# A change to a kernel

A Trainium2 kernel in Tile. Each change is traced through the code before it is run; then its result is given, and at the end why.

## The inputs

The reference program's inputs, by name, type and shape:

~~~text
x: float32 [4, 64, 64, 128]
L0_conv_cv1_w: float32 [64, 64]
L0_conv_cv1_g: float32 [64]
L0_conv_cv1_b: float32 [64]
L0_conv_in_proj_w: float32 [256, 64]
L0_conv_dw_w: float32 [3, 3, 1, 128]
L0_conv_dw_b: float32 [128]
L0_conv_x_proj_w: float32 [4, 36, 128]
L0_conv_dt_w: float32 [4, 128, 4]
L0_conv_dt_b: float32 [4, 128]
L0_conv_A_logs: float32 [512, 16]
L0_conv_Ds: float32 [512]
L0_conv_ln_g: float32 [128]
L0_conv_ln_b: float32 [128]
L0_conv_out_proj_w: float32 [64, 128]
L0_conv_cv2_w: float32 [64, 64]
L0_conv_cv2_g: float32 [64]
L0_conv_cv2_b: float32 [64]
L0_conv_bn0_g: float32 [64]
L0_conv_bn0_b: float32 [64]
L0_conv_c1_w: float32 [3, 3, 64, 64]
L0_conv_c1_b: float32 [64]
L0_conv_bn1_g: float32 [64]
L0_conv_bn1_b: float32 [64]
L0_conv_c2_w: float32 [3, 3, 64, 64]
L0_conv_c2_b: float32 [64]
L0_conv_bn2_g: float32 [64]
L0_conv_bn2_b: float32 [64]
L0_conv_c3_w: float32 [64, 64]
L0_conv_c3_b: float32 [64]
L0_conv_cv_w: float32 [64, 64]
L0_conv_cv_g: float32 [64]
L0_conv_cv_b: float32 [64]
L0_conv_cv3_w: float32 [128, 128]
L0_conv_cv3_g: float32 [128]
L0_conv_cv3_b: float32 [128]
L1_conv_ln1_w: float32 [128]
L1_conv_ln1_b: float32 [128]
L1_conv_in_proj_w: float32 [128, 512]
L1_conv_conv_w: float32 [256, 1, 3, 3]
L1_conv_conv_b: float32 [256]
L1_conv_x_proj_w: float32 [4, 40, 256]
L1_conv_dt_w: float32 [4, 256, 8]
L1_conv_dt_b: float32 [4, 256]
L1_conv_A_log: float32 [1024, 16]
L1_conv_Ds: float32 [1024]
L1_conv_onorm_w: float32 [256]
L1_conv_onorm_b: float32 [256]
L1_conv_out_proj_w: float32 [256, 128]
L1_conv_ln2_w: float32 [128]
L1_conv_ln2_b: float32 [128]
L1_conv_fc1_w: float32 [128, 512]
L1_conv_fc1_b: float32 [512]
L1_conv_fc2_w: float32 [512, 128]
L1_conv_fc2_b: float32 [128]
L2_conv_ln1_w: float32 [128]
L2_conv_ln1_b: float32 [128]
L2_conv_ln2_w: float32 [128]
L2_conv_ln2_b: float32 [128]
L2_conv_rel_pos: float32 [9, 8]
L2_conv_d_w1: float32 [392, 128]
L2_conv_d_b1: float32 [128]
L2_conv_d_w2: float32 [128, 1]
L2_conv_d_b2: float32 [1]
L2_conv_r_w1: float32 [392, 128]
L2_conv_r_b1: float32 [128]
L2_conv_r_w2: float32 [128, 1]
L2_conv_r_b2: float32 [1]
L2_conv_v_w: float32 [128, 128]
L2_conv_v_b: float32 [128]
L2_conv_o_w: float32 [128, 128]
L2_conv_o_b: float32 [128]
L2_conv_eml_gamma: float32 [1]
L2_conv_eml_lam: float32 [1]
L2_conv_eml_bias: float32 [1]
L3_conv_qkv_w: float32 [128, 384]
L3_conv_qkv_b: float32 [384]
L3_conv_proj_w: float32 [128, 128]
L3_conv_proj_b: float32 [128]
L3_conv_rpb: float32 [4, 13, 13]
L3_conv_g1_w: float32 [128, 64]
L3_conv_g1_b: float32 [64]
L3_conv_g2_w: float32 [64, 1]
L3_conv_g2_b: float32 [1]
~~~

## The kernel

This version passes the check below. Parts that the changes do not touch are left out, as marked.

~~~python
from contextlib import ExitStack
import numpy as np
import concourse.bass as bass
import concourse.tile as tile
from concourse import mybir
from concourse.masks import make_identity
F32 = mybir.dt.float32
BF16 = mybir.dt.bfloat16
AF = mybir.ActivationFunctionType
ALU = mybir.AluOpType
AX = mybir.AxisListType
PSUM = bass.MemoryType.PSUM
DRAM = bass.MemoryType.DRAM
P = 128
H = 64
HW = 64
L = HW * HW
T = 512
NCH = L // T
ROWS = T // HW
NS = 16
ND = 4
NG = 16
TS = 1024
HALVES = TS // T
NSTEP = L // TS
EPS = 1e-5
NEG = -1e30
RANKS = (4, 8)
TILES = (1, 2)
def image(t):
    return t.rearrange("p (r w) -> p r w", w=HW)
def chunk(c):
    return slice(c * T, (c + 1) * T)
# ... lines 35 to 42 stand in the diff
            nc.sync.dma_start(out=spread, in_=d_spread)
            nc.vector.tensor_copy(self.spread, spread)
        self.ident = pool.tile([P, P], F32, name="ident")
# ... lines 46 to 59 stand in the diff
    def __init__(self, engine, plan, kind):
        self.engine, self.plan, self.kind = engine, plan, kind
    def __getattr__(self, name):
        call = getattr(self.engine, name)
        kind = self.kind
        def counted(*args, **kw):
            out = kw.get("out", args[0] if args else None)
            if kind == "PE":
# ... lines 68 to 72 left out
                    us += 1.3
            else:
                us = (1.0e-3 if name.startswith("tensor_scalar") else 2.3e-3) * columns(out)
            self.plan.enter(kind, us)
            return call(*args, **kw)
        return counted
def columns(t):
    return int(np.prod(t.shape[1:]))
# ... lines 81 to 89 stand in the diff
        self.at = dict(PE=0.0, ACT=0.0, POOL=0.0)
        self.now, self.done = 0.0, 0.0
        self.posted, self.running = [], False
        self.tensor = Counted(nc.tensor, self, "PE")
        self.scalar = Counted(nc.scalar, self, "ACT")
        self.gpsimd = Counted(nc.gpsimd, self, "POOL")
        self.vector, self.sync = nc.vector, nc.sync
    def enter(self, kind, us):
        self.done = self.at[kind] = max(self.at[kind], self.done) + us
    def start(self):
        self.at = dict(PE=0.0, ACT=0.0, POOL=0.0)
# ... lines 101 to 106 left out
    def flush(self, *chains):
        posted, self.posted, held = self.posted, [], set()
        for chain, due, issue in posted:
            if chain in chains or due <= self.now and chain not in held:
                issue()
            else:
                held.add(chain)
                self.posted.append((chain, due, issue))
    def slot(self, u, sums):
        at = self.at
        self.now = u * UNIT
        self.flush()
        at["PE"] = max(at["PE"], self.now) + 1.1
        at["ACT"] = max(at["ACT"], at["PE"]) + 1.1
        at["POOL"] = max(at["POOL"], self.now - 1.2) + 2.4
        at["PE"] += sums
class Lane:
    def __init__(self, plan, gen):
        self.plan, self.gen = plan, gen
        self.next, self.ready, self.count = "", 0.0, 0
    def fits(self, more=0.0):
        plan = self.plan
        for what in self.next.split():
            if what == "SP":
                return self.ready <= plan.now
            kind = "ACT" if what == "TAB" else what
            start = max(plan.at[kind], self.ready)
            if start + USUAL[what] > plan.now + UNIT + SLACK[kind] + more:
                return False
        return True
    def step(self):
        plan = self.plan
        plan.done = max(self.ready, plan.now)
        try:
            self.next = next(self.gen)
        except StopIteration:
            return False
        self.ready = plan.done
        self.count += 1
        if isinstance(self.next, tuple):
            self.next, landed = self.next
            self.ready = max(self.ready, landed)
        return True
class ScanWeights:
    def __init__(self, tc, pool, layer, d_xp, d_dtw, d_av):
# ... lines 152 to 162 stand in the diff
        self.a = av[:, 0:n]
        nc.scalar.activation(self.a, self.a, AF.Exp)
        nc.vector.tensor_scalar_mul(self.a, self.a, -1.0)
        self.dtb = av[:, n : n + ND * nct].rearrange("p (k t) -> p k t", k=ND)
# ... lines 167 to 176 stand in the diff
        ]
NU = ND * NSTEP * NG
AHEAD = 22
class Scans:
    def __init__(self, tc, C, pool, psum, dram, tasks, plan):
        self.tc, self.nc, self.C, self.plan = tc, tc.nc, C, plan
        self.pool, self.psum, self.dram, self.tasks = pool, psum, dram, tasks
        self.live, self.later = {}, []
# ... lines 185 to 188 left out
    def view(t, k, c, part, parts):
        n = TS // parts
        at = c * TS + part * n
        if k % 2 == 0:
            return image(t[:, at : at + n])
        return t.rearrange("p (h w) -> p w h", w=HW)[:, at // HW : (at + n) // HW, :]
    def tile(self, name, bufs, tag=None, shape=(P, TS), dtype=F32):
        return self.pool.tile(list(shape), dtype, name=name, tag=tag or name, bufs=bufs)
    def bank(self):
        return self.psum.tile([P, T], F32, name="mp", tag="mp", bufs=1)
    def fetch(self, t):
# ... lines 200 to 205 stand in the diff
                cols = slice(c * TS, (c + 1) * TS)
                self.nc.sync.dma_start(out=xc[:, cols], in_=t.xcd[i][:, cols])
                yield
    def prepare(self, t, step):
        nc, W, half, post = self.plan, t.W, self.half, self.plan.post
        begin = self.plan.now
        k, c = t.steps[step]
        R = W.rank
        rows = R + 2 * NS
        xd = self.tile("xd", 1, shape=(P, T))
        if t.first is None:
            xdd = t.xdd[step] = self.dram.tile(
                [rows, TS], F32, name="xdd", tag=f"xdd{W.layer}", bufs=(4, 2 * len(t.steps))[W.layer]
            )
            ps = self.bank()
            for ti in range(W.nct):
                for i in range(HALVES):
                    nc.tensor.matmul(
                        image(ps[i * H : (i + 1) * H, :]),
                        W.xp[:, ti, k, :],
                        self.view(t.xc[ti], k, c, i, HALVES),
# ... lines 227 to 233 stand in the diff
                    nc.sync.dma_start(out=xdd[:, half(i)], in_=xd[i * H : i * H + rows, :])
            post("prep", store_xd)
            ready = max(self.plan.done, self.plan.now) + LANDING
            yield "PE"
        else:
            xdd, ready = t.first.xdd[step], begin
            for i in range(HALVES):
                nc.sync.dma_start(out=xd[i * H : i * H + R, :], in_=xdd[0:R, half(i)])
            yield "PE", self.plan.now + LANDING
        out = t.prepared[step] = {}
# ... lines 244 to 249 left out
        bias = W.dtb[:, k, t.ct : t.ct + 1]
        delta, low = self.tile("delta", 1), self.tile("low", 1)
        for i in range(HALVES):
            ps = self.bank()
            nc.tensor.matmul(
                ps,
                W.dtw[i * H : i * H + R, k, t.ct * P : (t.ct + 1) * P],
                xd[i * H : i * H + R, :],
# ... lines 258 to 261 left out
            nc.scalar.activation(low[:, half(i)], ps, AF.Abs, bias=bias)
            nc.scalar.activation(delta[:, half(i)], ps, AF.Relu, bias=bias)
            yield "PE" if i + 1 < HALVES else "ACT"
        nc.scalar.activation(low, low, AF.Exp, scale=-1.0)
        yield "ACT"
        nc.scalar.activation(low, low, AF.Ln, bias=1.0)
        yield "POOL"
        nc.gpsimd.tensor_add(delta, delta, low)
        yield "ACT POOL"
        parts = self.tile("parts", 1, shape=(P, 3, TS), dtype=BF16)
# ... lines 272 to 277 stand in the diff
        yield "ACT"
        nc.scalar.copy(parts[:, 1, :], delta)
        yield "POOL"
        nc.gpsimd.tensor_sub(parts[:, 2, :], delta, parts[:, 1, :])
        def own(part, j):
            if j == part == 0:
                out["delta"] = self.tile("dp", 2, shape=(96, 4, TS), dtype=BF16)
            nc.sync.dma_start(
                out=out["delta"][32 * part : 32 * part + 32, j, :], in_=parts[32 * j : 32 * j + 32, part, :]
            )
        for i in range(12):
            j, part = divmod(i, 3)
            post("rep", lambda part=part, j=j: own(part, j), begin + (9 + 0.7 * i) * UNIT)
        yield ""
    def unit(self, u):
        n, i = divmod(u, NU)
        step, g = divmod(i, NG)
        jj, j = divmod(g, 4)
        t = self.tasks[n]
        return t, step, jj, j, 4 * j + jj
# ... lines 298 to 304 stand in the diff
        t, step, jj, j, g = self.unit(u)
        dbu = self.live["dbu", u] = self.tile("dbu", 3)
        self.nc.gpsimd.tensor_mul(dbu, self.live.pop(("dub", u)), t.prepared[step]["B"])
    def decay(self, u):
        t, step, jj, j, g = self.unit(u)
        dp = t.prepared[step]["delta"]
        da = self.live["da", u] = self.psum.tile([P, TS], F32, name="da", tag="da", bufs=2)
        for i in range(HALVES):
            cols = self.half(i)
            self.nc.tensor.matmul(da[:, cols], self.C.spread[:, jj, :], dp[:, j, cols], start=True, stop=True)
        at = (t.steps[step][0] * t.W.nct + t.ct) * NG + g
        self.nc.scalar.activation(da, da, AF.Exp, scale=t.W.a[:, at : at + 1])
    def scan(self, u):
        nc = self.nc
        t, step, jj, j, g = self.unit(u)
        back = t.steps[step][0] >= 2
        way = slice(None, None, -1) if back else slice(None)
        if g == 0:
            t.states[step] = self.tile("state", 2, shape=(P, NG))
        da, dbu = self.live.pop(("da", u)), self.live.pop(("dbu", u))
        nc.vector.tensor_tensor_scan(
# ... lines 326 to 328 left out
            0.0 if step % NSTEP == 0 else t.states[step - 1][:, g : g + 1],
# ... lines 330 to 332 left out
        if step % NSTEP < NSTEP - 1:
            end = 0 if back else TS - 1
            nc.vector.tensor_copy(t.states[step][:, g : g + 1], da[:, end : end + 1])
        hc = self.live["hc", u] = self.tile("hc", 6)
        nc.vector.tensor_mul(hc, da, t.prepared[step]["C"])
    def sum_so_far(self, u, i):
        t, step, jj, j, g = self.unit(u)
        k, c = t.steps[step]
        if i == 0:
            self.live["yps"] = self.psum.tile([P, TS], F32, name="yps", tag="yps", bufs=1)
        if k == 0:
            if step == 0 and i == 0:
                t.skip = self.tile("skip", 1, shape=(P, P))
                self.nc.vector.tensor_scalar_mul(t.skip, self.C.ident, t.W.dsum[:, t.ct : t.ct + 1])
            lhs, rhs = t.skip, t.xc[t.ct]
        else:
            lhs, rhs = self.C.ident, t.y
        out = image(self.live["yps"][:, self.half(i)])
        self.nc.tensor.matmul(out, lhs, self.view(rhs, k, c, i, HALVES), start=True, stop=False)
    def add_up(self, u, i):
        for v in range(u - 3, u + 1):
            t, step, jj, j, g = self.unit(v)
# ... lines 355 to 361 stand in the diff
            )
            if i == HALVES - 1:
                del self.live["hc", v]
    def keep(self, u):
        nc = self.nc
        t, step, jj, j, g = self.unit(u)
        if g != NG - 1:
            return
        k, c = t.steps[step]
        if step == 0:
            t.y = self.pool.tile([P, L], F32, name="y", tag="y", bufs=1)
        nc.scalar.copy(self.view(t.y, k, c, 0, 1), image(self.live.pop("yps")))
        if step == len(t.steps) - 1:
            for c in range(NSTEP):
                cols = slice(c * TS, (c + 1) * TS)
                self.later.append(lambda t=t, cols=cols: nc.sync.dma_start(out=t.yd[:, cols], in_=t.y[:, cols]))
# ... lines 378 to 390 stand in the diff
                self.keep(u - 2)
            if 0 <= u + 3 < total:
                self.times_b(u + 3)
            if 0 <= u + 2 < total:
                self.decay(u + 2)
            if u >= 0 and u % NG in (2, 3):
                self.sum_so_far(u, u % NG - 2)
            if u >= 0 and u % 4 == 3:
                self.add_up(u, 0)
            if u > 0 and u % 4 == 0:
                self.add_up(u - 1, 1)
            self.plan.slot(u, (1.6 if u % 4 in (0, 3) else 0.0) + (2.1 if u % NG in (2, 3) else 0.0))
            ahead, rest = divmod(u + AHEAD, NG)
            if rest == 0:
                while pieces.step():
                    pass
# ... lines 407 to 418 stand in the diff
            if u >= 0:
                n, i = divmod(u, NU)
# ... lines 421 to 428 stand in the diff
            self.later.pop(0)()
class Side:
    def __init__(self, tc, C, pool, psum, dram, x_in, d0, d1, plan):
        self.tc, self.nc, self.C = tc, plan, C
        self.storing, self.free = set(), {}
        self.pool, self.psum, self.dram = pool, psum, dram
        nc = self.nc
        self.fold = self.tile("fold", shape=(P, 32))
        nc.vector.tensor_copy(self.fold, C.ident[:, 0:32])
        for i in range(1, 4):
            nc.vector.tensor_add(self.fold, self.fold, C.ident[:, 32 * i : 32 * i + 32])
# ... lines 440 to 455 left out
        for i in range(2):
            bias, g, b = (v[:, 4 + 3 * i + j : 5 + 3 * i + j] for j in range(3))
            nc.vector.scalar_tensor_tensor(self.cb[:, i : i + 1], bias, g, b, ALU.mult, ALU.add)
# ... lines 459 to 467 left out
        ps = self.bank()
# ... lines 469 to 474 left out
        ps = self.bank()
# ... lines 476 to 484 left out
        for b in range(nb):
            for layer in range(2):
                for ct in range(TILES[layer]):
                    key = layer, b, ct
                    self.xcd[key] = dram.tile([P, L], F32, name=f"xcd{layer}{b}{ct}")
                    self.yd[key] = dram.tile([P, L], F32, name=f"yd{layer}{b}{ct}")
                    self.xid[key] = dram.tile([P, L], F32, name=f"xid{layer}{b}{ct}")
                    self.szd[key] = dram.tile([P, L], F32, name=f"szd{layer}{b}{ct}")
            self.catd[b] = dram.tile([H, L], F32, name=f"catd{b}")
            self.ld[b] = [dram.tile([H, L], F32, name=f"ld{b}{i}") for i in range(2)]
    def tile(self, name, tag=None, shape=(P, T), bufs=1):
        if (tag or name) in self.storing:
            self.flush()
        return self.pool.tile(list(shape), F32, name=name, tag=tag or name, bufs=bufs)
    def bank(self):
        return self.psum.tile([P, T], F32, name="ms", tag="ms", bufs=1)
    def store(self, tag, out, in_):
        self.storing.add(tag)
        if self.nc.running:
            self.free[tag] = max(self.nc.done, self.nc.now) + LANDING
        self.nc.post("side", lambda: self.nc.sync.dma_start(out=out, in_=in_))
    def flush(self):
        self.nc.flush("side")
        self.storing.clear()
    def when(self, hint, tag):
        return hint, self.free.get(tag, 0.0)
    def weights(self, src):
        self.flush()
# ... lines 513 to 519 left out
    def fetch(self, name, src):
        t = self.tile(name, bufs=2)
        self.nc.sync.dma_start(out=t, in_=src)
        self.landed = self.nc.now + LANDING
        return t
# ... lines 525 to 527 left out
    def tap(self, ps, lhs, pad, row, dx, **kw):
        out, at = slice(max(1 - dx, 0), min(HW + 1 - dx, HW)), slice(max(dx - 1, 0), min(HW - 1 + dx, HW))
        self.nc.tensor.matmul(image(ps)[:, :, out], lhs, pad[:, row : row + ROWS, at], **kw)
    def rows(self, pad, part, src, first, count):
        nc = self.nc
        a, b = max(first, 0), min(first + count, HW)
        if a > first:
            nc.gpsimd.memset(pad[part, 0 : a - first, :], 0.0)
        if b < first + count:
            nc.gpsimd.memset(pad[part, b - first : count, :], 0.0)
        nc.sync.dma_start(out=pad[part, a - first : b - first, :], in_=image(src)[:, a:b, :])
    def halves(self, load):
        tiles = []
        def start(n):
            pad = self.tile("pad", shape=(P, HW // 2 + 2, HW), bufs=2)
            load(pad, n)
            tiles.append((pad, self.nc.now + ROWS_LANDING))
        start(0)
        return tiles, start
    def depthwise(self, w, bias, src, dst):
        nc, n = self.nc, 32
        yield "SP POOL"
        self.flush()
# ... lines 551 to 556 left out
        def load(pad, m):
            i, half = divmod(m, 2)
            for dy in range(3):
                self.rows(pad, slice(dy * n, (dy + 1) * n), src[i * n : (i + 1) * n], half * HW // 2 + dy - 1, HW // 2)
        tiles, start = self.halves(load)
        for m in range(8):
            i, half = divmod(m, 2)
# ... lines 564 to 576 left out
            self.act(o, ps, AF.Silu, bias=bias[:, i : i + 1])
            self.store("o", self.across(dst, i * n, n, 4 * half), o)
    def conv(self, w, src):
        lo, hi = slice(0, H), slice(H, P)
        yield "SP"
        self.flush()
        def load(pad, half):
            self.rows(pad, hi, src, half * HW // 2 - 1, HW // 2 + 2)
            self.rows(pad, lo, src, half * HW // 2, HW // 2)
        tiles, start = self.halves(load)
# ... lines 587 to 600 left out
    def centered(self, xs, i):
        C, ps = self.C, self.bank()
        if len(xs) == 1:
            self.nc.tensor.matmul(ps, C.cen128, xs[0], start=True, stop=True)
        else:
            for n, x in enumerate(xs):
                self.nc.tensor.matmul(ps, C.cen256 if n == i else C.neg256, x, start=n == 0, stop=n == 1)
        return ps
    def norm(self, xs, out, then):
        nc, C = self.nc, self.C
        ds, sqs = [], []
        for i in range(len(xs)):
            ps = self.centered(xs, i)
# ... lines 614 to 617 left out
            if len(xs) == 1:
                sq = self.tile("sq")
                nc.scalar.activation(sq, ps, AF.Square)
                sqs.append(sq)
            yield "ACT" if i + 1 == len(xs) > 1 else "PE"
        if len(xs) > 1:
            for x, d in zip(xs, ds):
                nc.scalar.activation(x, d, AF.Square)
                sqs.append(x)
            yield "PE"
# ... lines 628 to 638 stand in the diff
            nc.gpsimd.tensor_mul(d, d, rs)
            out.append(d)
            yield then if d is ds[-1] else "POOL"
    def pre0(self, b):
        nc = self.nc
        wt = self.weights(self.d0a[:, 0 : 3 * P])
        cv12, inp = wt[:, 0:P], wt[0:H, P : 3 * P]
        lo, hi = slice(0, H), slice(H, P)
        x = self.fetch("x", self.x0[b, :, chunk(0)])
        for c in range(NCH):
# ... lines 649 to 651 left out
            if c + 1 < NCH:
                x = self.fetch("x", self.x0[b, :, chunk(c + 1)])
            yield self.when("TAB", "d0")
            rl = self.tile("d0")
            self.act(rl, ps, AF.Silu, scale=self.cv12g, bias=self.cv12b)
            yield "PE POOL"
            l = self.tile("sq")
# ... lines 659 to 665 left out
            self.store("sq", self.ld[b][0][:, chunk(c)], l[hi])
# ... lines 667 to 674 left out
    def convs(self, b):
# ... lines 676 to 678 left out
        c3, cw = wt[:, 0:H], wt[:, H:].rearrange("p (n t c) -> p n t c", n=2, t=6)
        lo, hi = slice(0, H), slice(H, P)
        for i in range(2):
            for item in self.conv(cw[:, i], self.ld[b][i]):
# ... lines 683 to 687 left out
                nc.scalar.activation(l, ps, AF.Relu, scale=self.bn12g[i], bias=self.cb[:, i : i + 1])
                if i == 0:
                    self.store("d0", self.across(self.ld[b][1], 0, H, c), l)
# ... lines 691 to 698 left out
                nc.scalar.activation(o, ps, AF.Relu, bias=self.c3b)
                self.store("o", self.across(self.catd[b], 0, H, c), o)
                yield "PE"
    def post0(self, b):
        nc = self.nc
        lo, hi = slice(0, H), slice(H, P)
        wt = self.weights(self.d0b)
        cv, outp, cv3 = wt[lo, 0:H], wt[:, H : 2 * H], wt[:, P : 2 * P]
        y = self.fetch("x", self.yd[0, b, 0][:, chunk(0)])
        yield "PE", self.landed
        for c in range(NCH):
# ... lines 710 to 715 left out
            x = self.fetch("x", self.x0[b, :, chunk(c)])
            if c + 1 < NCH:
                y = self.fetch("x", self.yd[0, b, 0][:, chunk(c + 1)])
            (n,) = ns
            nc.scalar.activation(n, n, AF.Identity, scale=self.lng, bias=self.lnb)
# ... lines 721 to 726 left out
            r = self.tile("sq")
# ... lines 728 to 732 left out
            self.act(cat[hi], ps[hi, :], AF.Silu, scale=self.cvg[hi], bias=self.cvb[hi])
# ... lines 734 to 738 left out
            self.act(o, ps, AF.Silu, scale=self.cv3g, bias=self.cv3b)
# ... lines 740 to 743 left out
    def pre1(self, b):
        nc = self.nc
        inp = self.weights(self.w1a)
        x = self.fetch("x", self.x1[b, :, chunk(0)])
# ... lines 748 to 752 left out
        for c in range(NCH):
# ... lines 754 to 756 left out
            if c + 1 < NCH:
                x = self.fetch("x", self.x1[b, :, chunk(c + 1)])
            for m in range(2):
                ps = project(m, xn)
                yield self.when("ACT", "sq")
                xi = self.tile("sq")
                nc.scalar.activation(xi, ps, AF.Identity, bias=self.bias1[:, m : m + 1])
                self.store("sq", self.xid[1, b, m][:, chunk(c)], xi)
                yield "PE"
            for m in range(2, 4):
# ... lines 767 to 769 left out
                self.act(sz, ps, AF.Silu, bias=self.bias1[:, m : m + 1])
# ... lines 771 to 774 left out
    def post1(self, b, chunks=range(NCH), wt=None):
        nc = self.nc
        wt = self.weights(self.w1b) if wt is None else wt
# ... lines 778 to 789 left out
        for c in chunks:
            ns = []
            yield from self.norm(ys, ns, "ACT")
            x = self.fetch("x", self.x1[b, :, chunk(c)])
            for ct, n in enumerate(ns):
                nc.scalar.activation(n, n, AF.Identity, scale=self.onw[:, ct : ct + 1], bias=self.onb[:, ct : ct + 1])
# ... lines 796 to 811 left out
            for m in range(4):
# ... lines 813 to 815 left out
                nc.scalar.activation(hid[:, m, :], ps, AF.Identity, bias=self.bias1[:, 4 + m : 5 + m])
# ... lines 817 to 824 left out
            nc.scalar.activation(o, ps, AF.Identity, bias=self.fc2b)
            yield "POOL"
            nc.gpsimd.tensor_add(o, o, x2)
            if c != chunks[-1]:
                ys, szs = start(c + chunks.step)
            yield "PE", self.landed
            self.store("o", self.x2[b, :, chunk(c)], o)
class Aside(Side):
    def __init__(self, side, n, spans, bank):
        self.__dict__.update(side.__dict__)
# ... lines 835 to 839 left out
        names = ("d0", "d1", "sq", "x2", "o", "x", "x'")
        for i, name in enumerate(names):
            self.parts[name] = parts[n * len(names) + i]
    def tile(self, name, tag=None, shape=(P, T), bufs=1):
        tag = tag or name
        if tag == "big":
            return self.big
        if bufs == 2:
            self.turn += 1
            tag += "'" * (self.turn % 2)
        return self.parts[tag]
# ... lines 851 to 854 left out
def order(nb):
    scans = [(layer, b) for layer in range(2) for b in range(nb)]
    side = [("pre0", b, None, (0, b)) for b in range(1, nb)]
    for b in range(nb):
        side += [("convs", b, None, None), ("post0", b, (0, b), None), ("pre1", b, (0, b), (1, b))]
    side += [("post1", b, (1, b), None) for b in range(nb - 1)]
    at = {which: n for n, which in enumerate(scans)}
    side = [(name, b, at.get(after, -1), at.get(before, len(scans))) for name, b, after, before in side]
    return scans, side
def scan_layers(tc, C, nb, x_in, d0, s0, d1, s1, out):
    nc = tc.nc
    with ExitStack() as es:
        pool = es.enter_context(tc.tile_pool(name="scan", bufs=1))
        side_pool = es.enter_context(tc.tile_pool(name="side", bufs=1))
        psum = es.enter_context(tc.tile_pool(name="psum", bufs=1, space=PSUM))
        dram = es.enter_context(tc.tile_pool(name="dram", bufs=1, space=DRAM))
        Ws = [ScanWeights(tc, pool, i, *d) for i, d in enumerate((s0, s1))]
        plan = Plan(nc)
        side = Side(tc, C, side_pool, psum, dram, x_in, d0, d1, plan)
        side.x2 = out
        groups, work = order(nb)
        tasks, group = [], []
        for n, (layer, b) in enumerate(groups):
            first = None
            for ct in range(TILES[layer]):
                xcd = [side.xcd[layer, b, i] for i in range(TILES[layer])]
                t = Task(Ws[layer], b, ct, first, xcd, side.yd[layer, b, ct])
                first = first or t
# ... lines 883 to 889 stand in the diff
            nonlocal lane, current, credit
            u = n * NU + i
            done = group[n] - (1 if i >= 8 or n and group[n - 1] == group[n] else 2)
            left, rate = -(lane.count if lane else 0), 0.0
            for name, b, after, before in ([current] if lane else []) + work:
                left += PIECES[name]
                rate = max(rate, left / max(last[before] - 8 - u, 1))
            credit = min(max(credit, 0.0) + max(rate, PACE), 50.0)
            while lane or work:
                if not lane:
# ... lines 900 to 902 left out
                    lane = Lane(plan, getattr(side, current[0])(current[1]))
                late = last[current[3]] <= u or any(last[w[3]] <= u for w in work)
                if not late and (credit < 1.0 or not lane.fits(0.06 * credit)):
                    break
                if not lane.step():
                    lane = None
                credit -= 1.0
        with tc.manual_schedule():
            for _ in side.pre0(0):
# ... lines 912 to 914 left out
            plan.flush("side")
            plan.running = False
            spans = [pool.tile([P, L], F32, name=name, tag=name, bufs=1) for name in ("xc0", "xc1", "y")]
            wt = side.weights(side.w1b)
            lanes = [side] + [
                Aside(side, n, spans, bank)
# ... lines 921 to 923 left out
            while lanes:
                lanes = [lane for lane in lanes if next(lane, None) is not None]
NB = 9
PW = HW + 2
HR = HW // 2 + 2
class Edges:
    def __init__(self, tc, C, es, nb, x_in, x_out, d_w, d_rel, d_v):
        self.nc, self.C, self.x_in, self.x_out = tc.nc, C, x_in, x_out
        nc = self.nc
        wp = es.enter_context(tc.tile_pool(name="l2w", bufs=1))
        self.pool = es.enter_context(tc.tile_pool(name="l2k", bufs=1))
        self.psum = es.enter_context(tc.tile_pool(name="l2p", bufs=1, space=PSUM))
        self.dram = es.enter_context(tc.tile_pool(name="l2d", bufs=1, space=DRAM))
# ... lines 937 to 967 left out
        ps = self.bank()
# ... lines 969 to 978 left out
        ps = self.bank()
# ... lines 980 to 983 left out
        nc.vector.tensor_copy(fold, C.ident[:, 0:32])
        for j in range(1, 4):
            nc.vector.tensor_add(fold, fold, C.ident[:, 32 * j : 32 * j + 32])
# ... lines 987 to 998 left out
        nc.scalar.activation(self.gsp, self.gsp, AF.Ln, bias=1.0)
# ... lines 1000 to 1012 left out
    def tile(self, name, bufs=1, shape=(P, T)):
        return self.pool.tile(list(shape), F32, name=name, tag=name, bufs=bufs)
    def statistics(self, b, c):
        nc, C, at = self.nc, self.C, {}
        d = self.norm[b % 2][:, c, :]
        def load():
            at["x"] = self.tile("xs", 2)
            nc.sync.dma_start(out=at["x"], in_=self.x_in[b, :, chunk(c)])
        def center():
            ps = self.bank()
            nc.tensor.matmul(ps, C.cen128, at["x"], start=True, stop=True)
            nc.scalar.copy(d, ps)
        def square():
            at["sq"] = self.tile("sqs")
            nc.gpsimd.tensor_mul(at["sq"], d, d)
        def variance():
            self.variance(at["sq"], self.rstd[:, c, :])
        return [load, center, square, variance]
    def variance(self, sq, out):
        ps = self.bank()
        self.nc.tensor.matmul(ps, self.C.ones128, sq, start=True, stop=True)
        self.nc.scalar.copy(out, ps)
    def project(self, b, c):
        nc = self.nc
        n = self.norm[b % 2][:, c, :]
        s, r = divmod(c, 4)
        def scale():
# ... lines 1040 to 1046 left out
        return [scale] + [lambda i=i: part(i) for i in range(2)]
    def rows(self, pad, first, some, i):
        to = pad[:, first : first + some.shape[1], 1 : 1 + HW]
        self.nc.scalar.activation(to, some, AF.Identity, bias=self.inb[:, i : i + 1])
    def values(self, b, s):
        def part(c, rows, first):
# ... lines 1053 to 1056 left out
            self.rows(self.vals[s], first, image(ps), 2)
        pieces = [lambda r=r: part(4 * s + r, slice(0, ROWS), 1 + r * ROWS) for r in range(4)]
        edge = (4, slice(0, 1), HR - 1) if s == 0 else (3, slice(ROWS - 1, ROWS), 0)
        return pieces + [lambda: part(*edge)]
    def edge_row(self):
        for first, second in self.near:
            self.nc.scalar.copy(second[:, 0, :], first[:, HR - 2, :])
    def edges(self, b, s, side):
        nc = self.nc
        out, steps, gone = {}, 2 * NB, 0
# ... lines 1067 to 1078 left out
        for n in range(steps):
            m, t = divmod(n, NB)
# ... lines 1081 to 1088 left out
            dy, dx = divmod(t, 3)
            hids = []
            for pair in range(2):
# ... lines 1092 to 1098 left out
                nc.scalar.activation(hid, hid, AF.Gelu, bias=self.relb[:, m, t : t + 1])
# ... lines 1100 to 1103 left out
            while gone * steps < len(side) * (n + 1):
                side[gone]()
# ... lines 1106 to 1108 left out
    def gates(self, out, half, first, second):
# ... lines 1110 to 1112 left out
        def resistance():
# ... lines 1114 to 1121 left out
            nc.scalar.activation(e, e, AF.Ln, bias=1.0)
            self.roots(first)
# ... lines 1124 to 1133 left out
        def sigmoid():
            g = half["g"]
            table()
            nc.scalar.activation(g, g, AF.Exp, scale=-1.0)
# ... lines 1138 to 1158 left out
    def gather(self, b, s, half, alone=False):
# ... lines 1160 to 1163 left out
        def load(t):
            gd = half["gd"]
            spread[t] = self.tile("spread", 2, (P, 4, T))
            src = bass.AP(gd.tensor, gd.offset + t * T, [[0, P], [32 * T, 4], [1, T]])
            nc.sync.dma_start(out=spread[t], in_=src)
# ... lines 1169 to 1184 left out
    def outputs(self, b, s, half):
        nc, C = self.nc, self.C
        half["var"] = None
        def output(j):
            at = {}
            def load():
                at["x"] = self.tile("xo", 2)
                nc.sync.dma_start(out=at["x"], in_=self.x_in[b, :, chunk(4 * s + j)])
# ... lines 1193 to 1197 left out
            def square():
                at["sq"] = self.tile("sqo")
                nc.gpsimd.tensor_mul(at["sq"], half["acc"][:, j, :], half["acc"][:, j, :])
            def variance():
                if half["var"] is None:
                    half["var"] = self.tile("var", 1, (P, 4, T))
                self.variance(at["sq"], half["var"][:, j, :])
            return [load, center, square, variance]
        return staggered([output(j) for j in range(4)])
    def finish(self, b, s, half):
        nc = self.nc
        def scale(j):
            nc.gpsimd.tensor_mul(half["acc"][:, j, :], half["acc"][:, j, :], half["var"][:, j, :])
        def store(j):
            o = half["acc"][:, j, :]
            nc.scalar.activation(o, o, AF.Identity, scale=self.ln2w, bias=self.ln2b)
            nc.sync.dma_start(out=self.x_out[b, :, chunk(4 * s + j)], in_=o)
        return [lambda j=j, f=f: f(j) for j in range(4) for f in (scale, store)]
def staggered(chunks):
    pieces = [chunk[0] for chunk in chunks[:1]]
    for i, (_, center, square, _) in enumerate(chunks):
        pieces += [after[0] for after in chunks[i + 1 : i + 2]] + [center]
        pieces += [before[3] for before in chunks[max(i - 1, 0) : i]] + [square]
    return pieces + [chunk[3] for chunk in chunks[-1:]]
def first_ahead(chunks):
    pieces = [chunk[0] for chunk in chunks[:1]]
    for i, chunk in enumerate(chunks):
        pieces += [after[0] for after in chunks[i + 1 : i + 2]] + chunk[1:]
    return pieces
# ... lines 1227 to 1229 left out
def layer2(tc, C, nb, x_in, x_out, d_w, d_rel, d_v):
    with ExitStack() as es:
        E = Edges(tc, C, es, nb, x_in, x_out, d_w, d_rel, d_v)
        def run(pieces):
            for piece in pieces:
# ... lines 1235 to 1239 left out
        with tc.manual_schedule():
# ... lines 1241 to 1244 left out
            for b in range(nb):
                for s in range(2):
                    if s == 0:
                        early = project(b, [4]) + [E.edge_row]
                        ahead = merged(project(b, range(5, 8)), statistics(b + 1, range(5)))
                        second = E.rstd[:, 5:8, :]
                    else:
                        early = []
                        ahead = merged(project(b + 1, range(4)), statistics(b + 1, range(5, 8)))
                        second = E.rstd[:, 0:5, :]
                    ahead = merged(ahead, E.values(b, s))
                    if halves:
                        first = [halves[-3][2]["var"]] if len(halves) > 2 else []
                        second = [second] if s == 0 or b + 1 < nb else []
                        early = merged(E.gates(out, halves[-1][2], first, second), early)
                    if len(halves) > 2:
                        early = early + E.finish(*halves[-3])
                    if len(halves) > 1:
                        ahead = merged(E.outputs(*halves[-2]), ahead)
                    if halves:
                        ahead = merged(E.gather(*halves[-1]), ahead)
                    out = E.edges(b, s, early + ahead)
                    halves.append((b, s, {}))
            third, second, last = halves[-3:]
            gates = E.gates(out, last[2], [third[2]["var"]], [])
            run(merged(gates, E.finish(*third) + E.outputs(*second)))
            run(E.gather(*last, alone=True))
            E.roots([second[2]["var"]])
            run(E.finish(*second) + E.outputs(*last))
            E.roots([last[2]["var"]])
            run(E.finish(*last))
KS = 7
NQ = L // P
NKR = 8
CASES = (0, 1, 2, NQ - 2, NQ - 1)
def first_key_row(t):
    return min(max(2 * t - 3, 0), HW - NKR)
def window_masks():
    m = np.full((P, len(CASES), NKR * HW), NEG, np.float32)
# ... lines 1284 to 1290 left out
def layer3(tc, C, nb, x_in, y_out, d_w, d_v, d_b, d_rpb, d_mask):
    nc = tc.nc
    NH, HD = 4, 32
    with ExitStack() as es:
        dram = es.enter_context(tc.tile_pool(name="l3d", bufs=1, space=DRAM))
        wp = es.enter_context(tc.tile_pool(name="l3w", bufs=1))
        one = es.enter_context(tc.tile_pool(name="l3a", bufs=1))
        work = es.enter_context(tc.tile_pool(name="l3k", bufs=2))
        psum = es.enter_context(tc.tile_pool(name="l3p", bufs=2, space=PSUM))
# ... lines 1300 to 1319 left out
        bias = wp.tile([P, len(CASES), NH, NKR * HW], F32, name="bias")
        for i, t in enumerate(CASES):
            mask = work.tile([P, NKR * HW], F32, name="mask", tag="mask")
            nc.sync.dma_start(out=mask, in_=d_mask[:, i, :])
            for h in range(NH):
                for r in range(2):
# ... lines 1326 to 1331 left out
                    nc.sync.dma_start(
                        out=bias[r * HW : (r + 1) * HW, i, h, :].rearrange(
# ... lines 1334 to 1337 left out
                nc.vector.tensor_add(bias[:, i, h, :], bias[:, i, h, :], mask)
# ... lines 1339 to 1341 left out
        for b in range(nb):
# ... lines 1343 to 1346 left out
            for c in range(NCH):
# ... lines 1348 to 1357 left out
                nc.scalar.activation(g1[:, cols], ps[0:64, :], AF.Relu, bias=g1b)
# ... lines 1359 to 1372 left out
            nc.scalar.activation(gate, ps, AF.Exp, scale=-1.0, bias=ng2b)
            nc.vector.tensor_scalar_add(gate, gate, 1.0)
            nc.vector.reciprocal(gate, gate)
            for t in range(NQ):
# ... lines 1377 to 1381 left out
                else:
                    case, vals = CASES.index(t), ve[:, 0:4, :] if base == 0 else ve[:, 4:8, :]
# ... lines 1384 to 1388 left out
                total = work.tile([P, NH], F32, name="total", tag="total")
                st = work.tile([P, NH, 4, P], F32, name="st", tag="st", bufs=2)
                for pair in range(2):
                    two = slice(2 * pair, 2 * pair + 2)
                    s = work.tile([P, 2, T], F32, name="s", tag="s", bufs=3)
                    nc.vector.tensor_add(s, sps[:, two, :], bias[:, case, two, :])
                    nc.vector.tensor_reduce(nmax[:, two], s, AX.X, ALU.max, negate=True)
                    for i in range(2):
                        h = 2 * pair + i
                        nc.scalar.activation(
# ... lines 1399 to 1401 left out
                            bias=nmax[:, h : h + 1],
                            accum_out=total[:, h : h + 1],
                        )
                        tps = psum.tile([P, 4, P], F32, name="tps", tag="tps", bufs=2)
                        for j in range(4):
                            nc.tensor.transpose(tps[:, j, :], s[:, i, j * P : (j + 1) * P], C.ident)
# ... lines 1408 to 1415 left out
                nc.vector.reciprocal(total, total)
                wide_total = work.tile([P, NH, HD], F32, name="wide_total", tag="wide_total")
                nc.vector.tensor_copy(wide_total, total.unsqueeze(2).to_broadcast([P, NH, HD]))
                ps = psum.tile([P, 3, P], F32, name="ps", tag="ps", bufs=1)
                nc.tensor.transpose(ps[:, 0, :], wide_total.rearrange("p h d -> p (h d)"), C.ident)
                nc.tensor.transpose(ps[:, 1, :], x[:, toks], C.ident)
# ... lines 1422 to 1432 left out
def cols(*arrays):
    out = []
    for a in arrays:
        a = np.asarray(a)
        a = a.reshape(a.shape[0], -1)
        if a.shape[0] < P:
            a = np.concatenate([a, np.zeros((P - a.shape[0], a.shape[1]), a.dtype)])
        out.append(a)
    return np.ascontiguousarray(np.concatenate(out, 1))
def halves(a):
    a = np.asarray(a)
    return np.swapaxes(a.reshape(-1, P, *a.shape[1:]), 0, 1)
def scan_arrays(x_proj, dt_w, dt_b, a_log, d):
    nk, rows, di = x_proj.shape
    a = np.transpose(a_log.reshape(nk, di // 8, 8, NS), (3, 2, 0, 1)).reshape(P, nk * di // 8)
    return (
        np.ascontiguousarray(halves(np.transpose(np.pad(x_proj, ((0, 0), (0, H - rows), (0, 0))), (2, 0, 1)))),
        np.ascontiguousarray(np.transpose(dt_w, (2, 0, 1))),
        cols(a, np.swapaxes(halves(dt_b.T), 1, 2), halves(d.reshape(nk, di).T)),
    )
def selectors():
    gather = np.zeros((P, 4, 32), np.float32)
    for p in range(P):
# ... lines 1456 to 1461 stand in the diff
def folded_taps(a):
    return np.transpose(a.reshape(4, 32, 3, 3), (2, 1, 0, 3)).reshape(96, 12)
def pack1(p):
    return (
        cols(p["in_proj_w"]),
        cols(halves(p["out_proj_w"]), p["fc1_w"], halves(p["fc2_w"])),
        cols(
# ... lines 1469 to 1475 left out
def pack0(p):
    def low(a):
        return np.concatenate([np.zeros_like(a), a])
    def shuffled(a):
        return np.swapaxes(a.reshape(2, 64, *a.shape[1:]), 0, 1).reshape(a.shape)
    cv12 = np.zeros((P, P), np.float32)
    cv12[H:, :H] = p["cv1_w"].T
    cv12[:H, H:] = p["cv2_w"].T
    def paired(a):
        w = np.transpose(a.reshape(3, 3, H, H), (0, 2, 1, 3))
        return np.concatenate([both(w[1], w[0]), low(w[2])], 1)
    def both(one, two):
        return np.concatenate([one, two])
# ... lines 1489 to 1501 left out
def pack2(p):
    def everywhere(a):
        return np.broadcast_to(a.reshape(1, 1), (P, 1))
    return dict(
# ... lines 1506 to 1508 left out
        rel=np.ascontiguousarray(
            np.concatenate([p["d_w1"][384:], p["r_w1"][384:], p["rel_pos"].T], 1)
# ... lines 1511 to 1517 left out
def pack3(p):
    return dict(
        w=cols(p["qkv_w"], p["proj_w"], p["g1_w"]),
        v=cols(
            p["qkv_b"][0:P], p["qkv_b"][P : 2 * P], np.broadcast_to(p["g2_b"].reshape(1, 1), (P, 1)),
            p["g1_b"], p["g2_w"],
        ),
        b=np.ascontiguousarray(
            np.broadcast_to(np.stack([p["qkv_b"][2 * P :], p["proj_b"]]), (P, 2, P))
# ... lines 1527 to 1530 left out
def layers(tc, nb, x_in, y_out, units, d0, s0, d1, s1, d2, d3):
    with ExitStack() as es:
        const = es.enter_context(tc.tile_pool(name="const", bufs=1))
        dram = es.enter_context(tc.tile_pool(name="between", bufs=1, space=DRAM))
        C = Consts(tc, const, *units)
# ... lines 1536 to 1540 left out
def kernel(**inputs):
    import concourse.bacc as bacc
    from concourse.bass_utils import run_bass_kernel_spmd
    inputs = {name: np.asarray(a) for name, a in inputs.items()}
# ... lines 1545 to 1548 left out
    def load(name, a):
        name = f"in_{name}_dram"
        arrays[name] = np.ascontiguousarray(a)
        return nc.dram_tensor(name, a.shape, mybir.dt.from_np(a.dtype), kind="ExternalInput").ap()
# ... lines 1553 to 1555 left out
    x_in = load("x", np.transpose(x.reshape(nb, L, P), (0, 2, 1)))
# ... lines 1557 to 1566 left out
    weights = [[load(f"w{i}_{j}", a) for j, a in enumerate(group)] for i, group in enumerate(weights)]
# ... lines 1568 to 1572 left out
~~~

## The check

Each version is built for the chip and then run in the instruction-level simulator with its race detector on. The run must end, and the outputs must be finite and agree with the reference within bounds. A version can fail by a data race, a semaphore race, a deadlock, NaN or inf, wrong values, a read of memory that it has not written, or a refusal by the build. The simulator fills memory that was never written with NaN and refuses most reads of bytes that still belong to an earlier tile. Tile gives a tile its slot at its first write; tiles of one tag take their slots in the order in which the code first writes them, while other ready work may be reordered; a deadlock over slots is found when the kernel is built.

## Change 1, to the kernel above

~~~diff
--- before.py
+++ after.py
@@ -35,8 +35,9 @@
 class Consts:
     def __init__(self, tc, pool, d_gather, d_spread):
         nc = tc.nc
-        self.gather = pool.tile([P, 4, 32], F32, name="gather")
-        nc.sync.dma_start(out=self.gather, in_=d_gather)
+        gather = pool.tile([P, 56], F32, name="gather")
+        nc.sync.dma_start(out=gather, in_=d_gather)
+        self.gather = [gather[:, 24 - 8 * jj : 56 - 8 * jj] for jj in range(4)]
         self.spread = pool.tile([96, 4, P], BF16, name="spread")
         with tc.tile_pool(name="spread32", bufs=1) as tmp:
             spread = tmp.tile([96, 4, P], F32, name="spread32")
@@ -46,14 +47,12 @@
         make_identity(nc, self.ident)
         self.ones128 = pool.tile([P, P], F32, name="ones128")
         nc.vector.memset(self.ones128, 1.0 / 128.0)
-        self.ones256 = pool.tile([P, P], F32, name="ones256")
-        nc.vector.memset(self.ones256, 1.0 / 256.0)
         self.cen128 = pool.tile([P, P], F32, name="cen128")
         nc.vector.tensor_sub(self.cen128, self.ident, self.ones128)
         self.cen256 = pool.tile([P, P], F32, name="cen256")
-        nc.vector.tensor_sub(self.cen256, self.ident, self.ones256)
         self.neg256 = pool.tile([P, P], F32, name="neg256")
         nc.vector.memset(self.neg256, -1.0 / 256.0)
+        nc.vector.tensor_add(self.cen256, self.ident, self.neg256)
         self.eps = pool.tile([P, 1], F32, name="eps")
         nc.vector.memset(self.eps, EPS)
 class Counted:
@@ -81,9 +80,9 @@
 UNIT = 3.85
 USUAL = dict(PE=2.1, ACT=0.7, TAB=3.3, POOL=1.3)
 SLACK = dict(PE=1.2, ACT=2.2, POOL=3.0)
-LANDING = 6.0
+LANDING = 8.0
 FOUR_LANDING = 12.0
-ROWS_LANDING = 12.0
+ROWS_LANDING = 14.0
 class Plan:
     def __init__(self, nc):
         self.nc = nc
@@ -152,11 +151,7 @@
         nc = tc.nc
         self.layer, self.nct, self.rank = layer, TILES[layer], RANKS[layer]
         nct, rank = self.nct, self.rank
-        self.xp = pool.tile([P, nct, ND, H], F32, name=f"xp{layer}")
-        nc.sync.dma_start(out=self.xp, in_=d_xp)
-        self.dtw = pool.tile([H + rank, ND, nct * P], F32, name=f"dtw{layer}")
-        for i in range(HALVES):
-            nc.sync.dma_start(out=self.dtw[i * H : i * H + rank], in_=d_dtw)
+        self.nc, self.pool, self.d_xp, self.d_dtw = nc, pool, d_xp, d_dtw
         n = ND * nct * NG
         av = pool.tile([P, n + 2 * ND * nct], F32, name=f"av{layer}")
         nc.sync.dma_start(out=av, in_=d_av)
@@ -167,10 +162,20 @@
         ds = av[:, n + ND * nct :].rearrange("p (t k) -> p t k", t=nct)
         self.dsum = pool.tile([P, nct], F32, name=f"dsum{layer}")
         nc.vector.reduce_sum(self.dsum, ds, axis=AX.X)
+    def load(self):
+        nct, most = self.nct, max(TILES)
+        tile = self.pool.tile([P, most * ND * (H + P)], F32, name="xpdt", tag="xpdt", bufs=1)
+        self.xp = tile[:, 0 : nct * ND * H].rearrange("p (t k h) -> p t k h", t=nct, k=ND)
+        at = most * ND * H
+        self.dtw = tile[:, at : at + ND * nct * P].rearrange("p (k c) -> p k c", k=ND)
+        self.nc.sync.dma_start(out=self.xp, in_=self.d_xp)
+        for i in range(HALVES):
+            self.nc.sync.dma_start(out=self.dtw[i * H : i * H + self.rank], in_=self.d_dtw)
 class Task:
     def __init__(self, W, b, ct, first, xcd, yd):
         self.W, self.b, self.ct, self.xcd, self.yd = W, b, ct, xcd, yd
         self.first = first
+        self.x_done = False
         self.xc, self.xdd, self.prepared, self.states, self.y = [], {}, {}, {}, None
         self.steps = [
             (k, c) for k in range(ND) for c in (reversed(range(NSTEP)) if k >= 2 else range(NSTEP))
@@ -200,6 +205,7 @@
         if t.first:
             t.xc = t.first.xc
             return
+        self.plan.flush("side")
         t.xc = [self.pool.tile([P, L], F32, name=f"xc{i}", tag=f"xc{i}", bufs=1) for i in range(t.W.nct)]
         for c in range(NSTEP):
             for i, xc in enumerate(t.xc):
@@ -227,7 +233,7 @@
                         start=ti == 0,
                         stop=ti == W.nct - 1,
                     )
-            yield "ACT"
+                yield "PE" if ti + 1 < W.nct else "ACT"
             nc.scalar.copy(xd, ps)
             def store_xd():
                 for i in range(HALVES):
@@ -272,6 +278,7 @@
         nc.scalar.copy(parts[:, 0, :], delta)
         nc.gpsimd.tensor_mul(image(low), image(delta), self.view(t.xc[t.ct], k, c, 0, 1))
         yield "POOL"
+        t.x_done = step == len(t.steps) - 1
         dud = out["du"] = self.dram.tile([P, TS], F32, name="dud", tag="dud", bufs=3)
         post("prep", lambda: nc.sync.dma_start(out=dud, in_=low))
         nc.gpsimd.tensor_sub(delta, delta, parts[:, 0, :])
@@ -298,7 +305,7 @@
     def load(self, u):
         t, step, jj, j, g = self.unit(u)
         dud = t.prepared[step]["du"]
-        dub = self.live["dub", u] = self.tile("dub", 4)
+        dub = self.live["dub", u] = self.tile("dub", 5)
         src = bass.AP(dud.tensor, dud.offset + 8 * g * TS, [[0, NS], [TS, 8], [1, TS]])
         self.nc.sync.dma_start(out=dub, in_=src)
     def times_b(self, u):
@@ -355,7 +362,7 @@
             cols = self.half(i)
             self.nc.tensor.matmul(
                 self.live["yps"][32 * j : 32 * j + 32, cols],
-                self.C.gather[:, jj, :],
+                self.C.gather[jj],
                 self.live["hc", v][:, cols],
                 start=False,
                 stop=jj == 3,
@@ -378,13 +385,14 @@
     def run(self, between):
         total = NU * len(self.tasks)
         first = self.tasks[0]
+        first.W.load()
         for _ in self.fetch(first):
             pass
         for _ in self.prepare(first, 0):
             pass
         self.plan.start()
-        pieces, fetch = Lane(self.plan, iter(())), iter(())
-        for u in range(-6, total):
+        pieces, fetch, fetched = Lane(self.plan, iter(())), iter(()), 0
+        for u in range(-7, total):
             if u >= 0:
                 self.scan(u)
             if u >= 2:
@@ -407,12 +415,16 @@
                 self.plan.flush("prep", "rep")
             if rest == 0 and 0 < ahead < total // NG:
                 n, step = divmod(ahead, NU // NG)
-                if step == 0:
-                    self.plan.flush("side")
-                    fetch = self.fetch(self.tasks[n])
+                if step == 0 and self.tasks[n].W is not self.tasks[n - 1].W:
+                    self.tasks[n].W.load()
+                if step == 0 and fetched < n:
+                    fetch, fetched = self.fetch(self.tasks[n]), n
                     for _ in range(self.tasks[n].W.nct):
                         next(fetch, None)
                 pieces = Lane(self.plan, self.prepare(self.tasks[n], step))
+            n, step = divmod(ahead + 1, NU // NG)
+            if step == 0 and fetched < n < len(self.tasks) and self.tasks[n - 1].x_done:
+                fetch, fetched = self.fetch(self.tasks[n]), n
             next(fetch, None)
             while (pieces.count < rest - 2 or pieces.fits()) and pieces.step():
                 pass
@@ -421,8 +433,8 @@
                 if self.later:
                     self.later.pop(0)()
                 between(n, i)
-            if 0 <= u + 6 < total:
-                self.load(u + 6)
+            if 0 <= u + 7 < total:
+                self.load(u + 7)
         self.add_up(total - 1, 1)
         self.keep(total - 1)
         while self.later:
@@ -628,11 +640,11 @@
         ps = self.bank()
         for i, sq in enumerate(sqs):
             nc.tensor.matmul(
-                ps, C.ones128 if len(xs) == 1 else C.ones256, sq, start=i == 0, stop=i == len(xs) - 1
+                ps, C.ones128, sq, start=i == 0, stop=i == len(xs) - 1
             )
         yield "ACT"
         rs = sqs[0]
-        nc.scalar.activation(rs, ps, AF.Ln, bias=C.eps)
+        nc.scalar.activation(rs, ps, AF.Ln, bias=C.eps, scale=1.0 / len(xs))
         nc.scalar.activation(rs, rs, AF.Exp, scale=-0.5)
         yield "POOL"
         for d in ds:
@@ -883,7 +895,7 @@
                 tasks.append(t)
                 group.append(n)
         scans = Scans(tc, C, pool, psum, dram, tasks, plan)
-        last = {g: group.index(g) * NU - AHEAD - 1 for g in range(1, len(groups))}
+        last = {g: group.index(g) * NU - AHEAD - NG - 1 for g in range(1, len(groups))}
         last[len(groups)] = NU * len(tasks) - 16
         lane, current, credit = None, None, 0.0
         def between(n, i):
@@ -1456,6 +1468,7 @@
         for jj in range(4):
             gather[p, jj, 8 * jj + p % 8] = 1.0
     spread = np.tile(np.transpose(gather, (2, 1, 0)), (3, 1, 1))
+    gather = np.concatenate([gather[:, 3, :], np.zeros((P, 24), np.float32)], 1)
     return gather, np.ascontiguousarray(spread)
 def folded_bias(a):
     return np.tile(a.reshape(4, 32).T, (4, 1))
~~~

### Trace

1. The hunks, in order.
- `Consts`: `gather` becomes a [128, 56] tile with four column slices.
- `ones256` is removed; `cen256` is built from `neg256`.
- `LANDING` 8.0, `ROWS_LANDING` 14.0: plan estimates.
- `xp` and `dtw` leave the constructor; `load()` puts both in one tile, tag `xpdt`, bufs=1.
- `Task.x_done` is new.
- `fetch` calls `flush("side")`.
- `prepare` yields after each `ti`, with the `mp` bank open.
- `x_done` is set in `prepare`.
- `dub` gets 5 slots.
- `add_up` reads `gather[jj]`.
- `run`: `W.load()`, start at u = -7, earlier fetch of `xc`, `load(u + 7)`.
- `norm`: `ones128` with a scale.
- `last` moves 16 units earlier.
- `selectors` returns the [128, 56] array.

2. Gather. Do the slices reproduce the old matrices? `gather[:, 3, :]` has its 1 at column 24 + p%8, followed by 24 zero columns. Slice jj starts at 24 − 8jj and is 32 wide, so the 1 sits at 8jj + p%8. For jj=0 the slice is 24:56 with the 1 at 0..7. For jj=3 it is 0:32 with the 1 at 24..31. Starts are 96, 64, 32, 0 bytes, fp32-aligned. `spread` is computed before `gather` is reassigned, and one DMA fills all 56 columns.

3. Norm. `ident + (−1/256)` equals the old `cen256`, and the memset of `neg256` stands before the add. With two tiles the sum over `ones128` is S/128. The Trainium skill, "ScalarE: Activation LUTs", gives func(scale·in + bias), so `scale=0.5` yields ln(S/256 + eps), as before. With one tile the scale is 1.0.

4. `xpdt`. The tile has 2·4·192 = 1536 columns and `at` = 512. Layer 1: `xp` 0:512, `dtw` 512:1536. Layer 0: `xp` 0:256, `dtw` 512:1024. `dtw` is written on partitions i·64 .. i·64+rank and read at `W.dtw[i * H : i * H + R, ...]`, the same rows. Could layer 1's load precede a last read of layer 0's tile? It is called at `rest == 0`, `step == 0`, after `while pieces.step(): pass` has drained the last layer-0 `prepare`, the only printed reader of `xp` and `dtw`. The SP DMA waits on matmuls issued earlier, whose `xd` inputs come from ScalarE. Tasks are ordered layer 0 then layer 1, so the tag is loaded twice and never needed back.

5. The new yield. For nct=2 the group in `mp` is open across a yield, with start on ti=0 in partitions 0:64 and 64:128, separate quadrants. `Scans.bank()` is used only by `prepare` in the printed lines, and the side uses `ms`. No other `start=True` lands in that bank. For nct=1 the yield comes after the single trip, as before. One extra piece remains covered by the drain.

6. `load(u + 7)`: is `du` set and stored in time? `prepare` for global step s starts where u + 22 = 16s, that is u = 16s − 22. The drain and `flush("prep", "rep")` come at u = 16s − 6. The first load for step s is now at the end of u = 16s − 7, one trip before that flush; previously it came at the end of 16s − 6, after it. So the guarantee now rests on pacing.
At u = 16s − 7, rest = 15, and `pieces.count < rest - 2` forces count ≥ 13, or the end of `prepare`. Printed yields before `dud`: layer 0 first task: 1 (xp), 1 ("PE"), 2 (halves), "ACT", "POOL", "ACT POOL", "POOL" = 8, so piece 9 sets `out["du"]`. With nct=2 it is piece 10; for ct=1 piece 8. Lines 244 to 249 and 258 to 261 are left out and may hold further yields. Piece 10 is forced when rest − 2 > 9, rest = 12, u = 16s − 10. `out["du"]` exists three trips before the load.

7. Is the posted store issued before the load? `post` is left out (lines 101 to 106); `flush` issues an entry once `due <= self.now` and its chain is not held. `store_xd` sits ahead in "prep" but was posted near rest 0 to 4. With the default due near `plan.done` at the posting, the store must be due by `slot(16s − 7)`, now = (16s − 7)·3.85. The latest posting is at trip 16s − 10, leaving 11.55 µs. `done` derives from `at["POOL"]`. `slot` adds 2.4 per unit of 3.85, leaving 1.45 per unit. `prepare` adds four Pool operations of 2.3e-3·1024 = 2.36 each per 16 units, 9.4 of 23.2 spare; the side takes only pieces that `fits`, unless late. When pieces run through `fits`, they run earlier. The printed numbers leave several units of margin, though the exact due time cannot be formed.

8. First trip. `prepare(first, 0)` runs before `plan.start()`, and `load(0)` comes at the end of u = −7, where rest = 15, before the flush at u = −6. Whether `post` issues at once while `running` is false lies in the left-out lines. If it queued instead, `slot(-7)` sets now = −26.95 and a due of 0 or more would not be issued, so `load(0)` would read unwritten DRAM. The printed `store` tests `self.nc.running` and `pre0(0)` runs with it false, with `prepare` itself reading `xd` and posting. No printed line shows the store held back. At u = −7, ahead = 0: `divmod(1, 8)` gives step 1, so no early fetch, and the empty lane returns False.

9. `dub` slots. At trip u, `times_b(u + 3)` pops u+3, then `load(u + 7)` leaves u+4 .. u+7 plus the tile just read: 5. Slot reuse waits on `times_b(u + 2)`, issued a trip earlier. It reads `B` of its step; for u+3 = 16s that is trip 16s − 3, after the flush. The last load is unit total − 1 at u = total − 8. Space: +4096 bytes for `dub`; `xp`/`dtw` go from 3072 + 6144 to 6144, −3072; `ones256` −512; `gather` 512 to 224, −288. Net +224 bytes; the total cannot be formed.

10. Early fetch. `xc` tags have bufs=1. The new tiles are written once `tasks[n - 1].x_done`, set after the `tensor_mul` on `t.xc[t.ct]` in step 7. The `xp` matmuls came earlier, and `sum_so_far` reads `xc` only for k = 0, steps 0 to 3, long issued. For ct=1, `fetch` only aliases `first.xc` and returns; the next real fetch waits for that task's `x_done`. The SP DMA waits on a Pool operation already issued, whose inputs do not need later SP work, so no cycle forms.

11. Are all fetch DMAs issued before `prepare` reads? nct=2 gives 8 DMAs at one per trip. If `x_done` falls at rest 12, four are issued by rest 15 (c = 0, 1, both tiles), the fifth at rest 0. Step 0 reads c = 0 only; step 1 starts 16 trips later. The fallback branch keeps the old priming.

12. Is `xcd` stored before the early fetch? The window opens at u = n·256 − 38. `last` = n·256 − 39, so `between` at that trip sees `late`, does not break, and runs pending work to the end, as far as lines 900 to 902 allow. `flush("side")` in `fetch` then issues the posted stores before the first read.

13. Weighing. Steps 2 to 5 and 9 to 12 close on printed lines. No fault is certain. The riskiest access is `load(u + 7)` reading `dud` one trip before `flush("prep", "rep")`; `pieces.count < rest - 2` places the posting at least three units ahead, and `self.flush()` in `slot` issues it. A late store would show as an unwritten read; the 224 extra bytes are a smaller build risk. The forecast is a pass.

Verdict before the run: it passes the check (chance of passing: 66 in 100).

### Result

The version produced NaN or inf.

~~~text
NonfiniteError: dud_756 has 131072 nan elements, 100%
~~~

## Trying a fix

Steps 6 and 8 named this risk: `dud_756` has 131072 = 128·1024 elements, 100% NaN, so its posted store was not issued before `load(u + 7)`. A repair must flush "prep" before each step's first load, covering step 7's case too.

~~~diff
--- before.py
+++ after.py
@@ -305,4 +305,6 @@
     def load(self, u):
         t, step, jj, j, g = self.unit(u)
+        if g == 0:
+            self.plan.flush("prep")
         dud = t.prepared[step]["du"]
         dub = self.live["dub", u] = self.tile("dub", 5)
~~~

At `g == 0` the flush issues every queued "prep" entry in posting order, so the store of `dud` stands before the first load of each step, at u = -7 as well. The store's input was produced by a Pool operation already issued, so no cycle should form. No tile is added. What remains is a second fault behind the first: the 224 extra bytes, the earlier fetch of `xc`, or a left-out line. A pass is likely. Chance of passing: 85 in 100.

The patched version passed the check.

The run confirms that flushing "prep" before each step's first load removes the fault; the patched version was not run on a chip. It does not show which step failed. "A repair must flush" is too strong: a direct store would also do. The patch cures the fault and keeps the earlier load, giving up only due-time pacing of entries still queued there.

## Why change 1 failed

A time estimate does not order a queued store before its reader; only an issue that precedes the read in program order does. Before the change, `self.plan.flush("prep", "rep")` at trip 16s − 6 stood ahead of `load(u + 6)` at the end of that trip. `load(u + 7)` reads one trip earlier.

A chip would be harmed too: the load is issued before the store, so `dub` takes whatever that HBM held (not run).

The trace in hindsight. Step 6 found the place: "So the guarantee now rests on pacing." Step 7 closed it with "The printed numbers leave several units of margin, though the exact due time cannot be formed", and step 13 turned this into "`self.flush()` in `slot` issues it".

"At least three units ahead" counted only printed yields, although step 6 allowed for more; each further yield removes a unit. The margin also took the lane to be on time. A piece forced by `pieces.count < rest - 2` after `fits()` fails is behind the plan, and `self.ready = plan.done` carries that delay forward. No printed line put the store before the load, so the step was open.

Step 8 saw that a queued first store would leave `load(0)` without data, then set this aside because "No printed line shows the store held back". `post` is not printed, so the absence of such a line did not show it issued either. Its `divmod(1, 8)` should read `divmod(1, 16)`, since `NU // NG` = 256 / 16; the conclusion of no early fetch stands.

Step 11 counts four fetch DMAs by rest 15. The test of `x_done` precedes the pieces loop, so a flag set at rest 12 starts the fetch at rest 13, which gives three by rest 15 and the fourth at rest 0. The step's conclusion stands. Step 10's "in step 7" is wrong if it means a step of the task: `self.steps` has `ND * NSTEP` = 16 entries, so `x_done` turns true in step 15; its conclusion stands too. Step 13's "would show as an unwritten read" missed the NaN fill, which is what the message reports. Its "Steps 2 to 5 and 9 to 12 close on printed lines" was too strong: step 9 left the space total open, and step 12 leaned on the left-out lines 900 to 902.

To carry over. When a change moves a read earlier and its producer is queued for later issue, check that something that always issues the producer, such as an unconditional flush, still precedes the first read in program order. A time estimate that will probably release the store does not close the step.
